# Attention section: projection units reordered and spread over the head loop, per-weight load semaphores, shorter prologue

A Trainium2 kernel in raw Bass, reviewed for correctness before it was run.

## The reference

~~~python
import numpy as np
import jax
import jax.numpy as jnp
def _softmax(x, axis=-1):
    return jax.nn.softmax(x, axis=axis)
def _gelu(x):
    return jax.nn.gelu(x, approximate=True)
def _silu(x):
    return jax.nn.silu(x)
def _sigmoid(x):
    return jax.nn.sigmoid(x)
def _layernorm(x, axis=-1, eps=1e-05):
    m = jnp.mean(x, axis=axis, keepdims=True)
    v = jnp.var(x, axis=axis, keepdims=True)
    return (x - m) / jnp.sqrt(v + eps)
def _scatter_add(tgt, idx, src, axis=0):
    return tgt.at[idx].add(src)
def _segment_sum(src, seg, n):
    return jax.ops.segment_sum(src, seg, n)
kernel_name = 'mk_macaron_d1_jaxref_r8_1ba0fc'
def setup_inputs(seed: int=0):
    np.random.seed(seed)
    _w = jnp.asarray
    def _L0_attn_setup():
        import jax, jax.numpy as jnp
        import numpy as np
        DIM = 128
        HEADS = 16
        DIM_HEAD = 64
        INNER = HEADS * DIM_HEAD
        EPS = 1e-10
        def safe_softmax(s):
            m = jnp.max(s, axis=-1, keepdims=True)
            e = jnp.exp(s - m)
            return e / (jnp.sum(e, axis=-1, keepdims=True) + EPS)
        key = jax.random.key(seed)
        ks = jax.random.split(key, 6)
        B, N = (4, 256)
        x = jax.random.normal(ks[0], (B, N, DIM), dtype=jnp.float32)
        s_in = 1.0 / np.sqrt(DIM)
        s_inner = 1.0 / np.sqrt(INNER)
        Wq = jax.random.uniform(ks[1], (INNER, DIM), jnp.float32, -s_in, s_in)
        Wk = jax.random.uniform(ks[2], (INNER, DIM), jnp.float32, -s_in, s_in)
        Wv = jax.random.uniform(ks[3], (INNER, DIM), jnp.float32, -s_in, s_in)
        Wo = jax.random.uniform(ks[4], (DIM, INNER), jnp.float32, -s_inner, s_inner)
        bo = jax.random.uniform(ks[5], (DIM,), jnp.float32, -s_inner, s_inner)
        return {'x': x, 'Wq': Wq, 'Wk': Wk, 'Wv': Wv, 'Wo': Wo, 'bo': bo}
    _L0_attn_in = _L0_attn_setup()
    def _L0_ffn_setup():
        import jax, jax.numpy as jnp
        import numpy as np
        TOP_K = 8
        key = jax.random.key(seed)
        k0, k1, k2, k3, k4 = jax.random.split(key, 5)
        B, S, D, E, F = (4, 256, 128, 64, 96)
        scale = 0.02
        return {'hidden_states': jax.random.normal(k0, (B, S, D), dtype=jnp.float32), 'gate_w': jax.random.normal(k1, (E, D), dtype=jnp.float32) * scale, 'gate_proj': jax.random.normal(k2, (E, D, F), dtype=jnp.float32) * scale, 'up_proj': jax.random.normal(k3, (E, D, F), dtype=jnp.float32) * scale, 'down_proj': jax.random.normal(k4, (E, F, D), dtype=jnp.float32) * scale}
    _L0_ffn_in = _L0_ffn_setup()
    _d = {'L0_attn_x': _L0_attn_in['x'], 'L0_attn_Wq': _L0_attn_in['Wq'], 'L0_attn_Wk': _L0_attn_in['Wk'], 'L0_attn_Wv': _L0_attn_in['Wv'], 'L0_attn_Wo': _L0_attn_in['Wo'], 'L0_attn_bo': _L0_attn_in['bo'], 'L0_ffn_gate_w': _L0_ffn_in['gate_w'], 'L0_ffn_gate_proj': _L0_ffn_in['gate_proj'], 'L0_ffn_up_proj': _L0_ffn_in['up_proj'], 'L0_ffn_down_proj': _L0_ffn_in['down_proj']}
    _x0 = _d['L0_attn_x']
    _d['L0_attn_x'] = jax.random.normal(jax.random.fold_in(jax.random.key(seed), 1), (16, 256, 128), dtype=_x0.dtype)
    del _x0
    return _d
def reference(L0_attn_x, L0_attn_Wq, L0_attn_Wk, L0_attn_Wv, L0_attn_Wo, L0_attn_bo, L0_ffn_gate_w, L0_ffn_gate_proj, L0_ffn_up_proj, L0_ffn_down_proj):
    def _L0_attn_ref(x, Wq, Wk, Wv, Wo, bo):
        import jax, jax.numpy as jnp
        import numpy as np
        DIM = 128
        HEADS = 16
        DIM_HEAD = 64
        INNER = HEADS * DIM_HEAD
        EPS = 1e-10
        def safe_softmax(s):
            m = jnp.max(s, axis=-1, keepdims=True)
            e = jnp.exp(s - m)
            return e / (jnp.sum(e, axis=-1, keepdims=True) + EPS)
        B, N, _ = x.shape
        scale = DIM_HEAD ** (-0.5)
        def split_heads(t):
            return t.reshape(B, N, HEADS, DIM_HEAD).transpose(0, 2, 1, 3)
        q = split_heads(x @ Wq.T)
        k = split_heads(x @ Wk.T)
        v = split_heads(x @ Wv.T)
        sim = jnp.einsum('bhid,bhjd->bhij', q, k) * scale
        attn = safe_softmax(sim)
        out = jnp.einsum('bhij,bhjd->bhid', attn, v)
        out = out.transpose(0, 2, 1, 3).reshape(B, N, INNER)
        return out @ Wo.T + bo
    def _L0_ffn_ref(hidden_states, gate_w, gate_proj, up_proj, down_proj):
        import jax, jax.numpy as jnp
        import numpy as np
        TOP_K = 8
        B, S, D = hidden_states.shape
        E = gate_w.shape[0]
        x = hidden_states.reshape(-1, D)
        T = x.shape[0]
        logits = x @ gate_w.T
        probs = jax.nn.softmax(logits, axis=-1)
        top_w, top_i = jax.lax.top_k(probs, TOP_K)
        top_w = top_w / jnp.sum(top_w, axis=-1, keepdims=True)
        cw = jnp.zeros((T, E), dtype=x.dtype).at[jnp.arange(T)[:, None], top_i].add(top_w)
        def step(acc, params):
            wg, wu, wd, w_e = params
            h = jax.nn.silu(x @ wg) * (x @ wu)
            return (acc + h @ wd * w_e[:, None], None)
        acc0 = jnp.zeros_like(x)
        out, _ = jax.lax.scan(step, acc0, (gate_proj, up_proj, down_proj, cw.T))
        return out.reshape(B, S, D)
    x = L0_attn_x
    x = x + 0.5 * _L0_ffn_ref(_layernorm(x, axis=-1), L0_ffn_gate_w, L0_ffn_gate_proj, L0_ffn_up_proj, L0_ffn_down_proj)
    x = x + _L0_attn_ref(_layernorm(x, axis=-1), L0_attn_Wq, L0_attn_Wk, L0_attn_Wv, L0_attn_Wo, L0_attn_bo)
    x = x + 0.5 * _L0_ffn_ref(_layernorm(x, axis=-1), L0_ffn_gate_w, L0_ffn_gate_proj, L0_ffn_up_proj, L0_ffn_down_proj)
    return x
_drawn_inputs = setup_inputs
def setup_inputs(seed=0):
    import zlib
    import numpy as np
    out = dict(_drawn_inputs(seed))
    spreads = {}
    factors = {'L0_attn_Wq': 4.633,
     'L0_attn_Wk': 4.598,
     'L0_attn_bo': 2.804,
     'L0_ffn_gate_w': 8.0,
     'L0_ffn_gate_proj': 8.0,
     'L0_ffn_up_proj': 8.0,
     'L0_ffn_down_proj': 8.0}
    for name, (base, spread) in spreads.items():
        noise = np.random.default_rng([zlib.crc32(name.encode()), seed]).standard_normal(out[name].shape)
        drawn = base * np.exp(spread * noise) if base else spread * noise
        out[name] = jnp.asarray(drawn.astype(out[name].dtype))
    for name, factor in factors.items():
        out[name] = (out[name] * factor).astype(out[name].dtype)
    return out
~~~

## The kernel before

This version passed the check below.

Parts that the change does not touch are left out, as marked.

~~~python
import concourse.bass as bass
from concourse import mybir
from contextlib import ExitStack
FP32 = mybir.dt.float32
FP32R = mybir.dt.float32r
ALU = mybir.AluOpType
ACT = mybir.ActivationFunctionType
AX = mybir.AxisListType
P = 128
D = 128
BATCH, SEQ = 16, 256
E, F, TOP_K = 64, 96, 8
HEADS, DH = 16, 64
INNER = HEADS * DH
LN_EPS, SOFTMAX_EPS = 1e-5, 1e-10
TILES = BATCH * SEQ // P
BT = 4
NB = BT * P
BLOCKS = TILES // BT
GE = 4
GROUPS = E // GE
FS = P // GE
CPG = F // FS
CHUNKS = GROUPS * CPG
GW = CPG * P
UNROLL = 2
GPL = 2
LAG = 3
PAIR_CHUNKS = UNROLL * CHUNKS
STATS_AT, NORM_AT, TURN_AT, SPLIT_AT, LOGIT_AT, SHIFT_AT = 3, 6, 9, 11, 14, 17
EXP_AT, PROB_AT, TOP_AT, PICK_AT, WEIGHT_AT, WTURN_AT, WCOPY_AT = 19, 22, 25, 28, 31, 34, 36
PAIRS = HEADS // 2
PROB_SLOTS = 4
def macaron_block(nc, x, wq, wk, wv, wo, bo, gate_w, gate_proj, up_proj, down_proj, out):
# ... lines 35 to 37 left out
    with ctx:
        def sb(name, shape, dt=FP32, scope=ctx):
            return scope.enter_context(nc.sbuf_tensor(name, shape, dt))
        def sem(name):
            return ctx.enter_context(nc.semaphore(name))
        def weight_parts(name, scope=ctx):
            hi = sb(f"{name}_hi", [P, GROUPS, GW], FP32R, scope)
            with nc.sbuf_tensor(f"{name}_raw", [P, GROUPS, GW], FP32) as raw:
# ... lines 46 to 97 left out
        bank = [ctx.enter_context(nc.psum_tensor(f"bank{i}", [P, 512], FP32)) for i in range(8)]
# ... lines 99 to 104 left out
        def feed_forward(block, ph, loads):
            def s(name):
                return sem(f"{name}{ph}")
            NW = len(loads)
            WAYS = [[s(f"weight_in{g}_{m}_") for m in range(NW)] for g in range(GROUPS // GPL)]
# ... lines 110 to 121 left out
            SPLITS = [(g, m) for g in range(GROUPS) for m in range(NW)]
            EARLY = 2 * NW
# ... lines 124 to 136 left out
            @block.sync
            def _(sp):
                if ph == 0:
                    sp.dma_start(xs[:, 0:BT, :].rearrange("p (b s) d -> p b (s d)", s=2), x_v[:, 0:2, :]).then_inc(first_x_in, 16)
                for g in range(GROUPS // GPL):
                    for m, (view, raw, _hi, _lo) in enumerate(loads):
                        some = slice(g * GPL, (g + 1) * GPL)
                        sp.dma_start(raw[:, some, :], view[:, some, :]).then_inc(WAYS[g][m], 16)
                    if ph == 0 and g == 0:
                        sp.dma_start(xs[:, BT:TILES, :].rearrange("p (b s) d -> p b (s d)", s=2), x_v[:, 2:BATCH, :]).then_inc(x_in, 16)
                if ph == 1:
                    with sp.Fori(0, BLOCKS) as i:
                        sp.wait_ge(x_added, i + 1)
                        sp.dma_start(out_v[:, bass.ds(2 * i, 2), :],
                                     xs[:, bass.ds(BT * i, BT), :].rearrange("p (b s) d -> p b (s d)", s=2)).then_inc(x_out, 16)
                    sp.wait_ge(x_out, 16 * BLOCKS)
            @block.gpsimd
            def _(pool):
# ... lines 155 to 171 left out
                def body(i, first):
                    for c, blk, k in positions():
# ... lines 174 to 178 left out
                        nc.gpsimd.tensor_tensor(h_lo[:, c % LAG, :], act_buf[:, c % 3, :], h_hi[:, c % LAG, :].bitcast(FP32),
                                                ALU.subtract).then_inc(lo_done, 1)
                over_pairs(pool, body)
            @block.scalar
            def _(act):
                if ph == 0:
                    act.dma_start(rw[:, :], gate_w).then_inc(small_in, 16)
                def high_part(n):
                    g, m = SPLITS[n]
                    _view, raw, hi, _lo = loads[m]
                    act.wait_ge(WAYS[g // GPL][m], 16)
                    nc.scalar.activation(hi[:, g, :], raw[:, g, :], ACT.Copy).then_inc(weight_hi, 1)
                def exp_of(count):
                    act.wait_ge(shifted, count)
                    nc.scalar.activation(probs[:, :, :], rest[:, :, :], ACT.Exp).then_inc(exp_done, 1)
                def take_yT(down):
                    act.wait_ge(down_done, down)
                    nc.scalar.activation(yT[:, :], y_ps[:, :], ACT.Copy).then_inc(yT_done, 1)
                for n in range(EARLY):
                    high_part(n)
                exp_of(1)
                def high_h(i, c, reused):
                    act.wait_ge(h_done, i * PAIR_CHUNKS + c + 1)
                    if reused:
                        act.wait_ge(down_done, i * PAIR_CHUNKS + c + 1 - LAG)
                    nc.scalar.activation(h_hi[:, c % LAG, :], act_buf[:, c % 3, :], ACT.Copy).then_inc(hi_done, 1)
                def body(i, first):
                    for c, blk, k in positions():
                        act.wait_ge(gate_done, i * PAIR_CHUNKS + c + 1)
                        if not first or c >= 3:
                            act.wait_ge(lo_done, i * PAIR_CHUNKS + c - 2)
                        nc.scalar.activation(act_buf[:, c % 3, :], gate_ps[c % 2][:, :], ACT.Silu).then_inc(silu_done, 1)
                        if not first or c >= 1:
# ... lines 212 to 223 left out
            def _(pe):
# ... lines 225 to 254 left out
                def gate_up(i, c, first):
# ... lines 256 to 263 left out
                    split_product(gate_ps[c % 2][:, :], gate_hi[:, G, a:b], gate_lo[:, G, a:b],
                                  xnT_hi[:, blk, :], xnT_lo[:, blk, :], True, True).then_inc(gate_done, 1)
                    if not first or c >= 3:
                        pe.wait_ge(h_done, i * PAIR_CHUNKS + c - 2)
                    split_product(up_ps[c % 3][:, :], up_hi[:, G, a:b], up_lo[:, G, a:b],
                                  xnT_hi[:, blk, :], xnT_lo[:, blk, :], True, True).then_inc(up_done, 1)
                def spread_weights(i, c, first):
                    blk, G = c // CHUNKS, c % CHUNKS // CPG
                    if G == 0:
                        pe.wait_ge(wT_ready, i * UNROLL + blk + 1)
                    if not first or c >= 1:
                        pe.wait_ge(scaled, i * PAIR_CHUNKS + c)
                    nc.tensor.matmul(w_ps[:, :], spread[:, G, :], wT[:, blk, :],
                                     start=True, stop=True).then_inc(spread_done, 1)
                def down(i, d, first, taken):
                    kd = d % CHUNKS
                    G, a, b = kd // CPG, (kd % CPG) * P, (kd % CPG + 1) * P
                    pe.wait_ge(lo_done, i * PAIR_CHUNKS + d + 1)
                    if kd % CPG == 0:
                        split_weights(first, d // CHUNKS, G, NW - 1)
                    if taken is not None:
                        pe.wait_ge(yT_done, taken)
                    split_product(y_ps[:, :], down_hi[:, G, a:b], down_lo[:, G, a:b],
                                  h_hi[:, d % LAG, :], h_lo[:, d % LAG, :], kd == 0, kd == CHUNKS - 1).then_inc(down_done, 1)
                def body(i, first):
                    for c, blk, k in positions():
                        if first and c == 0:
                            for ahead in range(LAG):
                                gate_up(i, ahead, first)
                            turn_rows(weights_ready, 2, weights_turned)
                            pe.wait_ge(spread_made, 3)
                        if not first or c >= LAG:
                            gate_up(i, c, first)
                        if k % CPG == 0:
                            spread_weights(i, c, first)
                        before = i * UNROLL + blk
                        if not first or c >= LAG:
                            down(i, c - LAG, first, before if block_before(first, blk, k) else None)
                        if block_before(first, blk, k):
                            turn_y(before, before + 1)
# ... lines 304 to 311 left out
                for d in range(BLOCKS * CHUNKS - LAG, BLOCKS * CHUNKS):
                    down(0, d, False, None)
                turn_y(BLOCKS, BLOCKS + 1)
            @block.vector
            def _(dve):
                if ph == 0:
                    dve.wait_ge(small_in, 16)
                    nc.vector.tensor_copy(rw_hi[:, :], rw[:, :]).then_inc(rw_split, 1)
                    dve.wait_ge(rw_split, 1)
                    nc.vector.tensor_tensor(rw_lo[:, :], rw[:, :], rw_hi[:, :].bitcast(FP32), ALU.subtract).then_inc(rw_split, 1)
                    dve.wait_ge(first_x_in, 16)
                    dve.wait_ge(consts, 4)
                CHAIN = 2 + 5 + 7
                def over_experts(a):
                    return a.unsqueeze(2).broadcast_to([P, BT, E])
                def stage(k, tile0, done, nth, slot):
                    def step(ins, n):
# ... lines 329 to 339 left out
                    if k == NORM_AT:
                        dve.wait_ge(rstd_ready, nth)
                        for t in range(BT):
                            last = nc.vector.tensor_scalar(rows[:, t, :], xs[:, bass.ds(tile0 + t, 1), :].rearrange("p a d -> p (a d)"),
                                                           mean_var[:, t, 0:1], rstd[:, t:t + 1], ALU.subtract, ALU.mult)
                        last.then_inc(xn_ready, 1)
                    if k == SPLIT_AT:
                        dve.wait_ge(xn_turned, nth)
                        step(nc.vector.tensor_copy(xnT_hi[:, slot, :], aux[:, :]), 3)
                        nc.vector.tensor_tensor(xnT_lo[:, slot, :], aux[:, :], xnT_hi[:, slot, :].bitcast(FP32),
                                                ALU.subtract).then_inc(xnT_ready, 1)
                    lg = aux[:, 0:BT * E].rearrange("p (t e) -> p t e", e=E)
                    if k == SHIFT_AT:
                        dve.wait_ge(logits_done, nth)
                        step(nc.vector.tensor_reduce(col[:, 0, :], lg, AX.X, ALU.max), 4)
                        nc.vector.tensor_tensor(rest[:, :, :], lg, over_experts(col[:, 0, :]), ALU.subtract).then_inc(shifted, 1)
                    if k == PROB_AT:
                        dve.wait_ge(exp_done, nth)
                        step(nc.vector.tensor_reduce(col[:, 1, :], probs[:, :, :], AX.X, ALU.add), 5)
                        step(nc.vector.reciprocal(col[:, 2, :], col[:, 1, :]), 6)
                        nc.vector.tensor_tensor(probs[:, :, :], probs[:, :, :], over_experts(col[:, 2, :]), ALU.mult).then_inc(chain, 1)
                    if k == TOP_AT:
                        dve.wait_ge(chain, done + 7)
# ... lines 363 to 374 left out
                    if k == WEIGHT_AT:
                        step(nc.vector.tensor_scalar(col[:, 5, :], col[:, 4, :], -0.5, None, ALU.mult), 12)
                        step(nc.vector.scalar_tensor_tensor(out=rest[:, :, :], in0=rest[:, :, :], scalar=0.0, in1=probs[:, :, :],
                                                            op0=ALU.max, op1=ALU.subtract), 13)
                        nc.vector.tensor_tensor(probs[:, :, :], rest[:, :, :], over_experts(col[:, 5, :]), ALU.mult).then_inc(chain, 1)
                        dve.wait_ge(chain, done + CHAIN)
                        hi = rows[:, :, 0:E].bitcast(FP32R)
                        nc.vector.tensor_copy(hi, probs[:, :, :]).then_inc(weights_ready, 1)
                        dve.wait_ge(weights_ready, 2 * nth - 1)
                        nc.vector.tensor_tensor(rows[:, :, E:2 * E].bitcast(FP32R), probs[:, :, :], rows[:, :, 0:E],
                                                ALU.subtract).then_inc(weights_ready, 1)
                    if k == WCOPY_AT:
                        dve.wait_ge(weights_turned, nth)
                        nc.vector.tensor_copy(wT[:, slot, :], aux[:, :]).then_inc(wT_ready, 1)
                STAGES = (STATS_AT, NORM_AT, SPLIT_AT, SHIFT_AT, PROB_AT, TOP_AT, PICK_AT, WEIGHT_AT, WCOPY_AT)
# ... lines 390 to 393 left out
                def low_part(n):
                    g, m = SPLITS[n]
                    _view, raw, hi, lo = loads[m]
                    dve.wait_ge(weight_hi, n + 1)
                    nc.vector.tensor_tensor(lo[:, g, :], raw[:, g, :], hi[:, g, :].bitcast(FP32), ALU.subtract).then_inc(weight_lo, 1)
                for k in STAGES:
                    stage(k, 0, 0, 1, 0)
                    if k == NORM_AT and ph == 0:
                        for n in range(2):
                            low_part(n)
                    if k == SPLIT_AT:
                        for n in range(2 if ph == 0 else 0, EARLY):
                            low_part(n)
                if ph == 0:
                    dve.wait_ge(x_in, 16)
                def body(i, first):
                    for c, blk, k in positions():
# ... lines 411 to 413 left out
                        if c % CPG == 0:
                            dve.wait_ge(spread_done, i * (PAIR_CHUNKS // CPG) + c // CPG + 1)
                        nc.vector.tensor_tensor(buf, buf, w_ps[:, :], ALU.mult).then_inc(scaled, 1)
                        dve.wait_ge(scaled, at)
                        dve.wait_ge(up_done, at)
                        nc.vector.tensor_tensor(buf, buf, up_ps[c % 3][:, :], ALU.mult).then_inc(h_done, 1)
                        if first:
                            for n in splits_at(c):
                                low_part(n)
                        before = i * UNROLL + blk
                        if k in STAGES:
                            stage(k, (before + 1) * BT, (before + 1) * CHAIN, before + 2, 1 - blk)
                        if block_before(first, blk, k):
                            add_y(before, (before - 1) * BT)
                over_pairs(dve, body)
                add_y(BLOCKS, (BLOCKS - 1) * BT)
        def attention(block):
            weights_in, ones_made = sem("attn_weights_in"), sem("ones_made")
            w_hi_done, w_lo_done, qk_hi_done, projected = sem("w_hi_done"), sem("w_lo_done"), sem("qk_hi_done"), sem("projected")
            chain, var_ready, rstd_ready, xn_ready = sem("a_chain"), sem("a_var_ready"), sem("a_rstd_ready"), sem("a_xn_ready")
            xn_turned, xnT_hi_done, xnT_ready, unit_done = sem("a_xn_turned"), sem("a_xnT_hi_done"), sem("a_xnT_ready"), sem("unit_done")
            unit_taken = sem("unit_taken")
            scores_done, max_done, exp_done, sum_ready, inv_ready, scaled = (
                sem("scores_done"), sem("max_done"), sem("a_exp_done"), sem("sum_ready"), sem("inv_ready"), sem("a_scaled"))
            prob_turned, probT_ready, context_done, ctxT_ready = (sem("prob_turned"), sem("probT_ready"),
                                                                  sem("context_done"), sem("ctxT_ready"))
            added = sem("a_added")
            turn_ps, unit_ps, ctx_ps, out_ps = bank[4:8]
            UNITS = ([("qk", p) for p in range(6)] + [("v", (0, 0)), ("qk", 6), ("v", (1, 0)), ("qk", 7),
                                                       ("v", (0, 1)), ("v", (1, 1))])
            NU = len(UNITS)
            AHEAD = 4
            EXP_AHEAD = 3
            SCALED_AHEAD = 2
            w_staged = [prob[:, 0:2, :, :].rearrange("p a b c -> p (a b c)"), prob[:, 2:4, :, :].rearrange("p a b c -> p (a b c)"),
                        probT[:, 0:2, :, :].rearrange("p a b c -> p (a b c)")]
            W_SCALE = [DH ** -0.5, 1.0, 1.0]
            def unit_bank(u, first):
                return turn_ps if first and u % 2 else unit_ps
            def score_ps(h):
                return bank[h % 4]
            def later(b, h):
                return (b, h) if h < HEADS else (b + 1, h - HEADS)
            @block.sync
            def _(sp):
                for a, b in zip(w_staged, (wq, wk, wv)):
                    sp.dma_start(a, b).then_inc(weights_in, 16)
                for a, b in ((wo_s[:, :, :], wo),):
                    sp.dma_start(a, b).then_inc(weights_in, 16)
                sp.dma_start(bias_row[:, :], bo).then_inc(weights_in, 16)
            @block.gpsimd
            def _(pool):
                nc.gpsimd.memset(ones_row[:, :], 1.0).then_inc(ones_made, 1)
                def rstd_of(n):
                    pool.wait_ge(var_ready, n + 1)
                    nc.gpsimd.tensor_tensor(rstd[:, 0:2], var_eps[:, 0:2], neg_half[:, 0:2], ALU.pow).then_inc(rstd_ready, 1)
                rstd_of(0)
                rstd_of(1)
                with pool.Fori(0, BATCH) as b:
                    rstd_of(b + 2)
            @block.tensor
            def _(pe):
                def turn_xn(n, first):
                    pe.wait_ge(xn_ready, n + 1)
                    if not first:
                        pe.wait_ge(unit_taken, n * NU)
                    for s in range(2):
                        last = nc.tensor.transpose(unit_ps[:, s * P:(s + 1) * P], a_rows[:, s, :], ident[:, :])
                    last.then_inc(xn_turned, 1)
                def unit(n, u, first=False):
                    what, w = UNITS[u]
                    unit_ps = unit_bank(u, first)
                    if u == 0:
                        pe.wait_ge(xnT_ready, n + 1)
                    elif first:
                        if u >= 2:
                            pe.wait_ge(unit_taken, u - 1)
                    else:
                        pe.wait_ge(unit_taken, n * NU + u)
                    if what == "v":
                        s, half = w
                        a, b = slice(s * P, (s + 1) * P), slice(half * 512, (half + 1) * 512)
                        for n_part, (m_x, m_w) in enumerate(((a_xnT_hi, w_hi), (a_xnT_hi, w_lo), (a_xnT_lo, w_hi))):
                            last = nc.tensor.matmul(unit_ps[:, :], m_x[:, a], m_w[:, 2, b], start=(n_part == 0), stop=(n_part == 2))
                    else:
                        a = slice(w * P, (w + 1) * P)
                        for m in range(2):
                            for n_part, (m_w, m_x) in enumerate(((w_hi, a_xnT_hi), (w_hi, a_xnT_lo), (w_lo, a_xnT_hi))):
                                last = nc.tensor.matmul(unit_ps[:, m * SEQ:(m + 1) * SEQ], m_w[:, m, a], m_x[:, :],
                                                        start=(n_part == 0), stop=(n_part == 2))
                    last.then_inc(unit_done, 1)
                def scores(n, p, first=False):
                    pe.wait_ge(unit_taken, n * NU + UNITS.index(("qk", p)) + 1)
                    if not first:
                        pe.wait_ge(exp_done, n * HEADS + 2 * p - 2)
                    for qt in range(2):
                        for n_part, (m_q, m_k) in enumerate(((qk_hi, qk_hi), (qk_hi, qk_lo), (qk_lo, qk_hi))):
                            for hh in range(2):
                                r = slice(DH * hh, DH * hh + DH)
                                last = nc.tensor.matmul(score_ps(2 * p + hh)[:, qt * SEQ:(qt + 1) * SEQ],
                                                        m_q[r, p, 0, qt * P:(qt + 1) * P], m_k[r, p, 1, :],
                                                        start=(n_part == 0), stop=(n_part == 2))
                    last.then_inc(scores_done, 1)
                def turn(b, h):
                    pe.wait_ge(scaled, b * HEADS + h + 1)
                    if h >= 1:
                        pe.wait_ge(probT_ready, b * HEADS + h)
                    for kt in range(2):
                        for qt in range(2):
                            last = nc.tensor.transpose(turn_ps[:, kt * SEQ + qt * P:kt * SEQ + (qt + 1) * P],
                                                       prob[:, h % PROB_SLOTS, qt, kt * P:(kt + 1) * P], ident[:, :])
                    last.then_inc(prob_turned, 1)
                def context(b, p):
                    pe.wait_ge(probT_ready, b * HEADS + 2 * p + 2)
                    if p >= 1:
                        pe.wait_ge(ctxT_ready, b * PAIRS + p)
                    for kt in range(2):
                        for hh in range(2):
                            r, h = DH * hh, 2 * p + hh
                            last = nc.tensor.matmul(ctx_ps[r:r + DH, 0:SEQ], v_s[:, kt, h * DH:(h + 1) * DH],
                                                    probT[:, h % 4, kt, :], start=(kt == 0), stop=(kt == 1))
                    last.then_inc(context_done, 1)
                def project(b, p):
                    pe.wait_ge(ctxT_ready, b * PAIRS + p + 1)
                    if p == 0:
                        nc.tensor.matmul(out_ps[:, 0:2 * D].rearrange("p (s d) -> p s d", d=D), ones_row[:, :],
                                         bias_row[:, :].unsqueeze(1).broadcast_to([1, 2, D]), start=True, stop=False)
                    for s in range(2):
                        last = nc.tensor.matmul(out_ps[:, s * D:(s + 1) * D], ctxT[:, p % 2, s * P:(s + 1) * P], wo_s[:, p, :],
                                                start=False, stop=(p == PAIRS - 1 and s == 1))
                    last.then_inc(projected, 1)
                pe.wait_ge(weights_in, 16 * 5)
                pe.wait_ge(ones_made, 1)
                pe.wait_ge(w_lo_done, 3)
                turn_xn(0, True)
                for u in range(NU):
                    unit(0, u, True)
                turn_xn(1, False)
                scores(0, 0, True)
                scores(0, 1, True)
                with pe.Fori(0, BATCH) as b:
                    for t in range(PAIRS):
                        turn(b, 2 * t)
                        if t in (6, 7):
                            unit(b + 1, UNITS.index(("v", (t - 6, 0))))
                        n, h = later(b, 2 * t + AHEAD)
                        scores(n, h // 2)
                        if t == PAIRS - 1:
                            unit(b + 1, UNITS.index(("qk", t)))
                        turn(b, 2 * t + 1)
                        if t < PAIRS - 1:
                            unit(b + 1, UNITS.index(("qk", t)))
                        if t >= 1:
                            context(b, t - 1)
                        if t >= 2:
                            project(b, t - 2)
                    unit(b + 1, NU - 2)
                    context(b, PAIRS - 1)
                    project(b, PAIRS - 2)
                    unit(b + 1, NU - 1)
                    project(b, PAIRS - 1)
                    turn_xn(b + 2, False)
            @block.scalar
            def _(act):
                def take_qk(n, p, first):
                    act.wait_ge(unit_done, n * NU + UNITS.index(("qk", p)) + 1)
                    if not first:
                        act.wait_ge(scores_done, n * PAIRS + p + 1 - PAIRS)
                    nc.scalar.activation(qk_hi[:, p, :, :].rearrange("p a q -> p (a q)"), unit_bank(UNITS.index(("qk", p)), first)[:, :], ACT.Copy).then_inc(qk_hi_done, 1)
                def take_v(n, u, first):
                    s, half = UNITS[u][1]
                    act.wait_ge(unit_done, n * NU + u + 1)
                    if not first:
                        act.wait_ge(context_done, n * PAIRS - PAIRS + 4 * (half + 1))
                    if first:
                        act.wait_ge(unit_taken, u)
                    nc.scalar.activation(v_s[:, s, half * 512:(half + 1) * 512], unit_bank(u, first)[:, :], ACT.Copy).then_inc(unit_taken, 1)
                def exps(n, h, first=False):
                    act.wait_ge(max_done, n * HEADS + h + 1)
                    if not first:
                        act.wait_ge(prob_turned, n * HEADS + h + 1 - PROB_SLOTS)
                    for qt in range(2):
                        last = nc.scalar.activation(prob[:, h % PROB_SLOTS, qt, :], score_ps(h)[:, qt * SEQ:(qt + 1) * SEQ], ACT.Exp,
                                                    bias=neg_max[:, h, qt:qt + 1], accum_out=row_sum[:, h, qt:qt + 1])
                    last.then_inc(exp_done, 1)
                def take_turned(b, h):
                    act.wait_ge(prob_turned, b * HEADS + h + 1)
                    if h >= 4:
                        act.wait_ge(context_done, b * PAIRS + (h - 4) // 2 + 1)
                    nc.scalar.activation(probT[:, h % 4, :, :].rearrange("p k q -> p (k q)"), turn_ps[:, :],
                                         ACT.Copy).then_inc(probT_ready, 1)
                act.wait_ge(weights_in, 16 * 5)
                for m in range(3):
                    nc.scalar.activation(w_hi[:, m, :], w_staged[m], ACT.Copy, scale=W_SCALE[m]).then_inc(w_hi_done, 1)
                for u, (what, w) in enumerate(UNITS):
                    if what == "v":
                        take_v(0, u, True)
                    else:
                        take_qk(0, w, True)
                for h in range(EXP_AHEAD):
                    exps(0, h, True)
                with act.Fori(0, BATCH) as b:
                    for h in range(HEADS):
                        t = h // 2
                        if h == HEADS - 1:
                            take_qk(b + 1, t, False)
                        take_turned(b, h)
                        if h in (12, 14):
                            take_v(b + 1, UNITS.index(("v", (t - 6, 0))), False)
                        if h % 2 and t < PAIRS - 1:
                            take_qk(b + 1, t, False)
                        exps(*later(b, h + EXP_AHEAD), first=h + EXP_AHEAD < PROB_SLOTS)
                    take_v(b + 1, NU - 2, False)
                    take_v(b + 1, NU - 1, False)
            @block.vector
            def _(dve):
                CHAIN = 2
                def row(n, s):
                    return xs[:, bass.ds(2 * n + s, 1), :].rearrange("p a d -> p (a d)")
                def normalise(n, part):
                    if part == 0:
                        for s in range(2):
                            last = nc.vector.bn_stats(stats[:, s, :], row(n, s))
# ... lines 637 to 643 left out
                        nc.vector.tensor_scalar(var_eps[:, 0:2], mean_var[:, 0:2, 1], LN_EPS, None, ALU.add).then_inc(var_ready, 1)
                    else:
                        dve.wait_ge(rstd_ready, n + 1)
                        for s in range(2):
                            last = nc.vector.tensor_scalar(a_rows[:, s, :], row(n, s), mean_var[:, s, 0:1], rstd[:, s:s + 1],
                                                           ALU.subtract, ALU.mult)
                        last.then_inc(xn_ready, 1)
                def take_xn(n):
                    dve.wait_ge(xn_turned, n + 1)
                    nc.vector.tensor_copy(a_xnT_hi[:, :], unit_ps[:, 0:SEQ]).then_inc(xnT_hi_done, 1)
                    dve.wait_ge(xnT_hi_done, n + 1)
                    nc.vector.tensor_tensor(a_xnT_lo[:, :], unit_ps[:, 0:SEQ], a_xnT_hi[:, :].bitcast(FP32),
                                            ALU.subtract).then_inc(xnT_ready, 1)
                def low_qk(n, p, first=False):
                    dve.wait_ge(qk_hi_done, n * PAIRS + p + 1)
                    nc.vector.tensor_tensor(qk_lo[:, p, :, :].rearrange("p a q -> p (a q)"),
                                            unit_bank(UNITS.index(("qk", p)), first)[:, :],
                                            qk_hi[:, p, :, :].rearrange("p a q -> p (a q)").bitcast(FP32),
                                            ALU.subtract).then_inc(unit_taken, 1)
                def maxes(n, h):
                    dve.wait_ge(scores_done, n * PAIRS + h // 2 + 1)
                    nc.vector.tensor_reduce(neg_max[:, h, :], score_ps(h)[:, :].rearrange("p (t k) -> p t k", k=SEQ),
                                            AX.X, ALU.max, negate=True).then_inc(max_done, 1)
                def scale(n, h):
                    dve.wait_ge(exp_done, n * HEADS + h + 1)
                    nc.vector.tensor_scalar(row_inv[:, h, :], row_sum[:, h, :], SOFTMAX_EPS, None, ALU.add).then_inc(sum_ready, 1)
                    dve.wait_ge(sum_ready, n * HEADS + h + 1)
                    nc.vector.reciprocal(row_inv[:, h, :], row_inv[:, h, :]).then_inc(inv_ready, 1)
                    dve.wait_ge(inv_ready, n * HEADS + h + 1)
                    for qt in range(2):
                        last = nc.vector.tensor_scalar(prob[:, h % PROB_SLOTS, qt, :], prob[:, h % PROB_SLOTS, qt, :], row_inv[:, h, qt:qt + 1],
                                                       None, ALU.mult)
                    last.then_inc(scaled, 1)
                def take_context(b, p):
                    dve.wait_ge(context_done, b * PAIRS + p + 1)
                    if p >= 2:
                        dve.wait_ge(projected, b * PAIRS + p - 1)
                    nc.vector.tensor_copy(ctxT[:, p % 2, :], ctx_ps[:, 0:SEQ]).then_inc(ctxT_ready, 1)
                normalise(0, 0)
                normalise(0, 1)
                dve.wait_ge(weights_in, 16 * 5)
                for m in range(3):
                    dve.wait_ge(w_hi_done, m + 1)
                    nc.vector.scalar_tensor_tensor(out=w_lo[:, m, :], in0=w_staged[m], scalar=W_SCALE[m],
                                                   in1=w_hi[:, m, :].bitcast(FP32), op0=ALU.mult, op1=ALU.subtract).then_inc(w_lo_done, 1)
                take_xn(0)
                for p in range(PAIRS):
                    low_qk(0, p, True)
                normalise(1, 0)
                normalise(1, 1)
                for h in range(AHEAD):
                    maxes(0, h)
                for h in range(SCALED_AHEAD):
                    scale(0, h)
                with dve.Fori(0, BATCH) as b:
                    for h in range(HEADS):
                        t = h // 2
                        if h % 2 == 0 and t >= 2:
                            take_context(b, t - 2)
                        if h == 0:
                            take_xn(b + 1)
                        if h == HEADS - 1:
                            low_qk(b + 1, t)
                        maxes(*later(b, h + AHEAD))
                        if h % 2 and h < HEADS - 1:
                            low_qk(b + 1, t)
                        if h == HEADS - 1:
                            take_context(b, PAIRS - 2)
                        scale(*later(b, h + SCALED_AHEAD))
                        if h == 3:
                            normalise(b + 2, 0)
                        if h == 7:
                            normalise(b + 2, 1)
                    take_context(b, PAIRS - 1)
                    dve.wait_ge(projected, b * PAIRS + PAIRS)
                    here = xs[:, bass.ds(2 * b, 2), :]
                    nc.vector.tensor_tensor(here, here, out_ps[:, 0:2 * D].rearrange("p (s d) -> p s d", d=D),
                                            ALU.add).then_inc(added, 1)
        with nc.Block() as block:
            feed_forward(block, 0, [(gate_proj, gate_raw, gate_hi, gate_lo), (up_proj, up_raw, up_hi, up_lo),
                                     (down_proj, down_raw, down_hi, down_lo)])
# ... lines 725 to 728 left out
_SHAPE = (16, 256, 128)
def kernel(**inputs):
# ... lines 731 to 735 left out
    def columns(w):
        w = w.reshape(GROUPS, GE, D, CPG, FS).transpose(2, 0, 3, 1, 4)
        return w.reshape(D, GROUPS, GW)
    down = a["ffn_down_proj"].reshape(GROUPS, GE, CPG, FS, D).transpose(1, 3, 0, 2, 4).reshape(P, GROUPS, GW)
    laid = {
        "x": a["attn_x"],
        "wq": a["attn_Wq"].T, "wk": a["attn_Wk"].T, "wv": a["attn_Wv"].T,
        "wo": a["attn_Wo"].T.reshape(PAIRS, P, D).transpose(1, 0, 2),
        "bo": a["attn_bo"].reshape(1, D),
        "gate_w": a["ffn_gate_w"].T,
        "gate_proj": columns(a["ffn_gate_proj"]), "up_proj": columns(a["ffn_up_proj"]), "down_proj": down,
    }
    nc = _bacc.Bacc("TRN2", target_bir_lowering=False, num_devices=1)
    arrays, args = {}, {}
    for name, v in laid.items():
        arrays[f"in_{name}"] = v = _np.ascontiguousarray(v)
        args[name] = nc.dram_tensor(f"in_{name}", v.shape, _mybir.dt.from_np(v.dtype), kind="ExternalInput").ap()
    args["out"] = nc.dram_tensor("out_x", _SHAPE, _mybir.dt.float32, kind="ExternalOutput").ap()
    macaron_block(nc, **args)
    r = _run(nc, [arrays], core_ids=[0])
    return r.results[0]["out_x"]
~~~

## The change

The attention phase should start sooner and keep the tensor engine evenly fed. Each of Wq, Wk and Wv gets its own arrival semaphore, so the splitting and the first projections begin as soon as their weight has landed, and the first scores, maxima and exponentials run between the prologue's units. The twelve projection units of a batch are placed at chosen heads through `UNIT_AT`; the last two of a batch run in that batch's own iteration, and the transpose of the next normalised rows moves to head 3. Explicit waits before overwriting q/k and v are dropped, because the new tensor-engine order already places each unit after the last reader.

~~~diff
--- before.py
+++ after.py
@@ -427,9 +427,9 @@
                             add_y(before, (before - 1) * BT)
                 over_pairs(dve, body)
                 add_y(BLOCKS, (BLOCKS - 1) * BT)
         def attention(block):
-            weights_in, ones_made = sem("attn_weights_in"), sem("ones_made")
+            qkv_in, wo_in, ones_made = [sem(f"w{m}_in") for m in "qkv"], sem("wo_in"), sem("ones_made")
             w_hi_done, w_lo_done, qk_hi_done, projected = sem("w_hi_done"), sem("w_lo_done"), sem("qk_hi_done"), sem("projected")
             chain, var_ready, rstd_ready, xn_ready = sem("a_chain"), sem("a_var_ready"), sem("a_rstd_ready"), sem("a_xn_ready")
             xn_turned, xnT_hi_done, xnT_ready, unit_done = sem("a_xn_turned"), sem("a_xnT_hi_done"), sem("a_xnT_ready"), sem("unit_done")
             unit_taken = sem("unit_taken")
@@ -438,11 +438,15 @@
             prob_turned, probT_ready, context_done, ctxT_ready = (sem("prob_turned"), sem("probT_ready"),
                                                                   sem("context_done"), sem("ctxT_ready"))
             added = sem("a_added")
             turn_ps, unit_ps, ctx_ps, out_ps = bank[4:8]
-            UNITS = ([("qk", p) for p in range(6)] + [("v", (0, 0)), ("qk", 6), ("v", (1, 0)), ("qk", 7),
-                                                       ("v", (0, 1)), ("v", (1, 1))])
+            UNITS = [("qk", 0), ("qk", 1), ("qk", 2), ("qk", 3), ("v", (0, 0)), ("qk", 4), ("v", (1, 0)),
+                     ("qk", 5), ("qk", 6), ("v", (0, 1)), ("qk", 7), ("v", (1, 1))]
             NU = len(UNITS)
+            LATE = 10
+            TAIL = HEADS
+            UNIT_AT = {5: 0, 6: 1, 7: 2, 9: 3, 10: 4, 11: 5, 12: 6, 13: 7, 15: 8, TAIL: 9, 1: 10, 2: 11}
+            XN_AT = 3
             AHEAD = 4
             EXP_AHEAD = 3
             SCALED_AHEAD = 2
             w_staged = [prob[:, 0:2, :, :].rearrange("p a b c -> p (a b c)"), prob[:, 2:4, :, :].rearrange("p a b c -> p (a b c)"),
@@ -451,17 +455,18 @@
             def unit_bank(u, first):
                 return turn_ps if first and u % 2 else unit_ps
             def score_ps(h):
                 return bank[h % 4]
+            def unit_beside(b, h):
+                return [(b if u >= LATE else b + 1, u) for u in [UNIT_AT[h]]] if h in UNIT_AT else []
             def later(b, h):
                 return (b, h) if h < HEADS else (b + 1, h - HEADS)
             @block.sync
             def _(sp):
-                for a, b in zip(w_staged, (wq, wk, wv)):
-                    sp.dma_start(a, b).then_inc(weights_in, 16)
-                for a, b in ((wo_s[:, :, :], wo),):
-                    sp.dma_start(a, b).then_inc(weights_in, 16)
-                sp.dma_start(bias_row[:, :], bo).then_inc(weights_in, 16)
+                for a, b, arrived in zip(w_staged, (wq, wk, wv), qkv_in):
+                    sp.dma_start(a, b).then_inc(arrived, 16)
+                sp.dma_start(wo_s[:, :, :], wo).then_inc(wo_in, 16)
+                sp.dma_start(bias_row[:, :], bo).then_inc(wo_in, 16)
             @block.gpsimd
             def _(pool):
                 nc.gpsimd.memset(ones_row[:, :], 1.0).then_inc(ones_made, 1)
                 def rstd_of(n):
@@ -491,8 +496,10 @@
                     else:
                         pe.wait_ge(unit_taken, n * NU + u)
                     if what == "v":
                         s, half = w
+                        if first:
+                            pe.wait_ge(w_lo_done, 3)
                         a, b = slice(s * P, (s + 1) * P), slice(half * 512, (half + 1) * 512)
                         for n_part, (m_x, m_w) in enumerate(((a_xnT_hi, w_hi), (a_xnT_hi, w_lo), (a_xnT_lo, w_hi))):
                             last = nc.tensor.matmul(unit_ps[:, :], m_x[:, a], m_w[:, 2, b], start=(n_part == 0), stop=(n_part == 2))
                     else:
@@ -541,54 +548,54 @@
                     for s in range(2):
                         last = nc.tensor.matmul(out_ps[:, s * D:(s + 1) * D], ctxT[:, p % 2, s * P:(s + 1) * P], wo_s[:, p, :],
                                                 start=False, stop=(p == PAIRS - 1 and s == 1))
                     last.then_inc(projected, 1)
-                pe.wait_ge(weights_in, 16 * 5)
+                turn_xn(0, True)
+                pe.wait_ge(w_lo_done, 2)
+                for u in range(LATE):
+                    unit(0, u, True)
+                    if u in (1, 2):
+                        scores(0, u - 1, True)
+                pe.wait_ge(unit_taken, LATE)
+                pe.wait_ge(wo_in, 32)
                 pe.wait_ge(ones_made, 1)
-                pe.wait_ge(w_lo_done, 3)
-                turn_xn(0, True)
-                for u in range(NU):
-                    unit(0, u, True)
-                turn_xn(1, False)
-                scores(0, 0, True)
-                scores(0, 1, True)
                 with pe.Fori(0, BATCH) as b:
                     for t in range(PAIRS):
                         turn(b, 2 * t)
-                        if t in (6, 7):
-                            unit(b + 1, UNITS.index(("v", (t - 6, 0))))
+                        for n, u in unit_beside(b, 2 * t):
+                            unit(n, u)
                         n, h = later(b, 2 * t + AHEAD)
                         scores(n, h // 2)
+                        turn(b, 2 * t + 1)
                         if t == PAIRS - 1:
-                            unit(b + 1, UNITS.index(("qk", t)))
-                        turn(b, 2 * t + 1)
-                        if t < PAIRS - 1:
-                            unit(b + 1, UNITS.index(("qk", t)))
-                        if t >= 1:
+                            context(b, t - 1)
+                        for n, u in unit_beside(b, 2 * t + 1):
+                            unit(n, u)
+                        if 2 * t + 1 == XN_AT:
+                            turn_xn(b + 1, False)
+                        if 1 <= t < PAIRS - 1:
                             context(b, t - 1)
                         if t >= 2:
                             project(b, t - 2)
-                    unit(b + 1, NU - 2)
                     context(b, PAIRS - 1)
                     project(b, PAIRS - 2)
-                    unit(b + 1, NU - 1)
+                    for n, u in unit_beside(b, TAIL):
+                        unit(n, u)
                     project(b, PAIRS - 1)
-                    turn_xn(b + 2, False)
             @block.scalar
             def _(act):
-                def take_qk(n, p, first):
-                    act.wait_ge(unit_done, n * NU + UNITS.index(("qk", p)) + 1)
-                    if not first:
-                        act.wait_ge(scores_done, n * PAIRS + p + 1 - PAIRS)
-                    nc.scalar.activation(qk_hi[:, p, :, :].rearrange("p a q -> p (a q)"), unit_bank(UNITS.index(("qk", p)), first)[:, :], ACT.Copy).then_inc(qk_hi_done, 1)
-                def take_v(n, u, first):
-                    s, half = UNITS[u][1]
+                def take_unit(n, u, first=False):
+                    what, w = UNITS[u]
                     act.wait_ge(unit_done, n * NU + u + 1)
-                    if not first:
-                        act.wait_ge(context_done, n * PAIRS - PAIRS + 4 * (half + 1))
-                    if first:
-                        act.wait_ge(unit_taken, u)
-                    nc.scalar.activation(v_s[:, s, half * 512:(half + 1) * 512], unit_bank(u, first)[:, :], ACT.Copy).then_inc(unit_taken, 1)
+                    if what == "qk":
+                        nc.scalar.activation(qk_hi[:, w, :, :].rearrange("p a q -> p (a q)"), unit_bank(u, first)[:, :],
+                                             ACT.Copy).then_inc(qk_hi_done, 1)
+                    else:
+                        s, half = w
+                        if first:
+                            act.wait_ge(unit_taken, u)
+                        nc.scalar.activation(v_s[:, s, half * 512:(half + 1) * 512], unit_bank(u, first)[:, :],
+                                             ACT.Copy).then_inc(unit_taken, 1)
                 def exps(n, h, first=False):
                     act.wait_ge(max_done, n * HEADS + h + 1)
                     if not first:
                         act.wait_ge(prob_turned, n * HEADS + h + 1 - PROB_SLOTS)
@@ -601,31 +608,27 @@
                     if h >= 4:
                         act.wait_ge(context_done, b * PAIRS + (h - 4) // 2 + 1)
                     nc.scalar.activation(probT[:, h % 4, :, :].rearrange("p k q -> p (k q)"), turn_ps[:, :],
                                          ACT.Copy).then_inc(probT_ready, 1)
-                act.wait_ge(weights_in, 16 * 5)
-                for m in range(3):
+                def high_w(m):
+                    act.wait_ge(qkv_in[m], 16)
                     nc.scalar.activation(w_hi[:, m, :], w_staged[m], ACT.Copy, scale=W_SCALE[m]).then_inc(w_hi_done, 1)
-                for u, (what, w) in enumerate(UNITS):
-                    if what == "v":
-                        take_v(0, u, True)
-                    else:
-                        take_qk(0, w, True)
-                for h in range(EXP_AHEAD):
-                    exps(0, h, True)
+                high_w(0)
+                high_w(1)
+                for u in range(LATE):
+                    take_unit(0, u, True)
+                    if u == 1:
+                        high_w(2)
+                    if 2 <= u < 2 + EXP_AHEAD:
+                        exps(0, u - 2, True)
                 with act.Fori(0, BATCH) as b:
                     for h in range(HEADS):
-                        t = h // 2
-                        if h == HEADS - 1:
-                            take_qk(b + 1, t, False)
                         take_turned(b, h)
-                        if h in (12, 14):
-                            take_v(b + 1, UNITS.index(("v", (t - 6, 0))), False)
-                        if h % 2 and t < PAIRS - 1:
-                            take_qk(b + 1, t, False)
+                        for n, u in unit_beside(b, h):
+                            take_unit(n, u)
                         exps(*later(b, h + EXP_AHEAD), first=h + EXP_AHEAD < PROB_SLOTS)
-                    take_v(b + 1, NU - 2, False)
-                    take_v(b + 1, NU - 1, False)
+                    for n, u in unit_beside(b, TAIL):
+                        take_unit(n, u)
             @block.vector
             def _(dve):
                 CHAIN = 2
                 def row(n, s):
@@ -653,8 +656,12 @@
                     nc.vector.tensor_copy(a_xnT_hi[:, :], unit_ps[:, 0:SEQ]).then_inc(xnT_hi_done, 1)
                     dve.wait_ge(xnT_hi_done, n + 1)
                     nc.vector.tensor_tensor(a_xnT_lo[:, :], unit_ps[:, 0:SEQ], a_xnT_hi[:, :].bitcast(FP32),
                                             ALU.subtract).then_inc(xnT_ready, 1)
+                def low_w(m):
+                    dve.wait_ge(w_hi_done, m + 1)
+                    nc.vector.scalar_tensor_tensor(out=w_lo[:, m, :], in0=w_staged[m], scalar=W_SCALE[m],
+                                                   in1=w_hi[:, m, :].bitcast(FP32), op0=ALU.mult, op1=ALU.subtract).then_inc(w_lo_done, 1)
                 def low_qk(n, p, first=False):
                     dve.wait_ge(qk_hi_done, n * PAIRS + p + 1)
                     nc.vector.tensor_tensor(qk_lo[:, p, :, :].rearrange("p a q -> p (a q)"),
                                             unit_bank(UNITS.index(("qk", p)), first)[:, :],
@@ -680,40 +687,40 @@
                         dve.wait_ge(projected, b * PAIRS + p - 1)
                     nc.vector.tensor_copy(ctxT[:, p % 2, :], ctx_ps[:, 0:SEQ]).then_inc(ctxT_ready, 1)
                 normalise(0, 0)
                 normalise(0, 1)
-                dve.wait_ge(weights_in, 16 * 5)
-                for m in range(3):
-                    dve.wait_ge(w_hi_done, m + 1)
-                    nc.vector.scalar_tensor_tensor(out=w_lo[:, m, :], in0=w_staged[m], scalar=W_SCALE[m],
-                                                   in1=w_hi[:, m, :].bitcast(FP32), op0=ALU.mult, op1=ALU.subtract).then_inc(w_lo_done, 1)
                 take_xn(0)
-                for p in range(PAIRS):
-                    low_qk(0, p, True)
+                low_w(0)
+                low_w(1)
+                for u in range(LATE):
+                    if UNITS[u][0] == "qk":
+                        low_qk(0, UNITS[u][1], True)
+                    if u == 1:
+                        low_w(2)
+                    if u in (1, 2):
+                        maxes(0, 2 * u - 2)
+                        maxes(0, 2 * u - 1)
                 normalise(1, 0)
-                normalise(1, 1)
-                for h in range(AHEAD):
-                    maxes(0, h)
                 for h in range(SCALED_AHEAD):
                     scale(0, h)
+                normalise(1, 1)
                 with dve.Fori(0, BATCH) as b:
                     for h in range(HEADS):
                         t = h // 2
                         if h % 2 == 0 and t >= 2:
                             take_context(b, t - 2)
-                        if h == 0:
+                        if h == XN_AT:
                             take_xn(b + 1)
-                        if h == HEADS - 1:
-                            low_qk(b + 1, t)
                         maxes(*later(b, h + AHEAD))
-                        if h % 2 and h < HEADS - 1:
-                            low_qk(b + 1, t)
+                        for n, u in unit_beside(b, h):
+                            if UNITS[u][0] == "qk":
+                                low_qk(n, UNITS[u][1])
                         if h == HEADS - 1:
                             take_context(b, PAIRS - 2)
                         scale(*later(b, h + SCALED_AHEAD))
-                        if h == 3:
+                        if h == 5:
                             normalise(b + 2, 0)
-                        if h == 7:
+                        if h == 9:
                             normalise(b + 2, 1)
                     take_context(b, PAIRS - 1)
                     dve.wait_ge(projected, b * PAIRS + PAIRS)
                     here = xs[:, bass.ds(2 * b, 2), :]
~~~

## The check

The check is the build for the chip, then a run in the instruction-level simulator with its race detector on. The run must end, and the outputs must be finite and agree with the reference within bounds. The ways it can end:

A. it passes
B. a data race: two accesses to the same memory (SBUF, PSUM or DRAM) that nothing orders, a PSUM bank conflict among them
C. a semaphore race: a wait that different increments can meet, or an increment or clear that is not ordered with a wait and can change what the wait sees
D. deadlock or hang: instructions wait on each other for ever, whether the build finds the cycle, the simulator stops, or the run times out
E. NaN or inf turns up in an output or on the way
F. wrong values: finite, but they differ from the reference by more than the check allows
G. a read of memory that was never written or still holds another tile's data, or an access out of bounds
H. the build refuses the kernel: no space, an operand or instruction that the hardware rules do not allow, or a check of the builder such as low-precision accumulation
I. the chip stops the program with an error

## The review, before the run

**Reuse of `qk_hi`, `qk_lo`, `v_s` (waits removed).** `take_unit` now waits only on `unit_done`, so the check is that PE order puts each unit after the old readers.
- PE order in trip b is: `scores(b,2)`, unit(b,10); unit(b,11), `scores(b,3)`, `turn_xn(b+1)`, context 0; `scores(b,4)`, unit(b+1,0), context 1; unit 1, `scores(b,5)`, unit 2, context 2; `scores(b,6)`, unit 3, context 3; unit 4, `scores(b,7)`, unit 5, context 4; unit 6, `scores(b+1,0)`, unit 7, context 5; `scores(b+1,1)`, context 6, unit 8; context 7, unit 9.
- Each qk p unit follows `scores(b,p)`. The closest is qk2 at head 7 after `scores(b,2)` at t=0. qk7 waits for the next trip.
- v half 0 (units 4, 6) follows context(b,3). v half 1 (unit 9 at `TAIL`, unit 11 in the next trip) follows context(b,7).
- Matmuls complete in program order (the Trainium skill, PSUM page), so `unit_done` covers these reads. The old code already relied on this with `last.then_inc`.

**Reads of v and q/k.**
- context(b,4) needs unit 11 of b. ACT takes it at h=2, and `turn_xn(b+1)` waits `unit_taken >= 12(b+1)` before any context of that trip.
- `scores(b,7)` waits 12b+11; unit 10 is taken at h=1.

**`unit_taken`, incremented by ACT and DVE.**
- In the loop each unit waits `n * NU + u`, so takes are strictly serial.
- In the prologue ACT waits `act.wait_ge(unit_taken, u)` for v (4, 6, 9). The qk unit after a v is ordered by `qk_hi_done`, which ACT raises after the v copy. The old prologue used the same pattern.
- Ten prologue takes plus two in trip 0 make 12, and 12 per trip after that.

**PSUM banks.**
- Odd prologue units use `turn_ps`. `pe.wait_ge(unit_taken, LATE)` clears it before `turn(0,0)`.
- `unit_ps` passes unit 11, `turn_xn`, `take_xn`, unit 0 through `unit_taken` and `xnT_ready`.
- Score banks keep the `exp_done` wait.
- `ctx_ps` and `out_ps` are protected by `ctxT_ready`. `project(b-1,7)` precedes context(b,0). `project(b,0)` follows `take_context(b,0)`, which DVE issues after the previous residual add.

**Staged weights in `prob` and `probT`.** This place deserves the least trust, because exponentials now run between the prologue's units.
- `exps(0,0)` overwrites the wq staging area, but waits `max_done >= 1`. DVE issues `maxes(0,0)` after `low_w(0)`, `low_w(1)` and `low_w(2)`.
- `probT` is first written after `scale(0,0)`, which is also after `low_w(2)`.
- `high_w(m)` waits its own DMA; DVE inherits that through `w_hi_done`.
- PE waits `w_lo_done` 2, then 3 for v, and `wo_in` 32, the full count of both DMAs.

**Normalised rows.** `take_xn(b+1)` at h=3 precedes `normalise(b+2,1)` at h=9, so `a_rows` has been read. `a_xnT` is rewritten only after `turn_xn(b+1)`, behind unit(b,11). `normalise` still reaches batch 17, as before, so the xs range is unchanged.

**Deadlock, prologue.**
- ACT: take 0, take 1, `high_w(2)`, take 2, `exps(0,0)`.
- DVE: low_qk 0, low_qk 1, `low_w(2)`, maxes 0 and 1.
- PE: unit 0, unit 1, `scores(0,0)` (needs `unit_taken` 1), unit 2. No cycle.

**Deadlock, loop, tightest places.**
- unit(b,11) needs `low_qk(b,7)` at DVE h=1, which needs ACT's take of unit 10 at h=1, issued before it on PE.
- context(b,7) needs `take_context(b,6)` at DVE h=15, behind `low_qk(b+1,6)`. That needs unit 8, issued before context 7.
- unit 9 needs that same `low_qk`; ACT takes unit 9 at its own tail, and `UNITS[9]` is v, so DVE has nothing to take there.
- All close.

**Rest.** Three more semaphores are allocated. Units 10 and 11 of batch 16 are never issued and never awaited. Arithmetic and parts of each product are the same.

Chances: A 88, B 4, C 2, D 2, E 0.5, F 1.5, G 0.5, H 1, I 0.5.

Forecast: A.

## The result

The version passed the check.

## Why

The change removes two explicit waits and replaces them with tensor-engine program order. `take_qk` used to wait on `scores_done`, and `take_v` on `context_done`. In the loop the new `take_unit` waits only on `act.wait_ge(unit_done, n * NU + u + 1)`. That suffices if every unit is issued after the last matmul that reads the operands it replaces.

**q and k.** In trip b, `scores(b,2)` to `scores(b,7)` stand at heads 0, 2, 4, 6, 8 and 10. The units that replace qk2 to qk6 stand at heads 7, 9, 11, 13 and 15, and the one for qk7 at head 1 of the next trip. Each of these gaps is seven heads. Scores 0 and 1 ran in the trip before, or in the prologue for batch 0. DVE's write of `qk_lo` waits on `qk_hi_done`, so it comes later still.

**v.** The margins here are much smaller. Half 0 is last read by `context(b,3)` in the t=4 pass; only `project(b,2)` and `turn(b,10)` separate it from unit 4. Half 1 is last read by `context(b,7)`, and unit 9 follows it in the tail after `project(b,6)`. With unit 9 ahead of `context(b,7)`, where the old code had its v unit, ACT could overwrite `v_s` under that context's reads. The old code had a `context_done` wait for this case. Not run.

**Late units.** Units 10 and 11 of batch b run at heads 1 and 2 of trip b. `turn_xn(b + 1)` waits for `unit_taken` 12(b+1), so both have been taken before any context of that trip. Trip 0 counts ten takes in the prologue plus these two, which is 12. Using `b + 1` for the late units would make unit 10 in trip 0 wait for `unit_taken` 22 when only ten takes have been made. Not run.

**Normalised rows.** The last reader of `a_xnT` for batch b is unit 11 at head 2. `turn_xn(b + 1)` follows it on PE, and `take_xn(b + 1)` waits for `xn_turned`. Unit 0 then waits for `xnT_ready`, so it cannot overwrite `unit_ps` before DVE has read it.

**Staged weights.** Exponentials now run between the prologue's units, and `prob` is also the staging area of wq and wk. `exps(0,0)` waits for `max_done` 1. DVE reaches `maxes(0, 0)` only after all three `low_w` calls, so each staged copy has been read. `probT`, which holds wv, is first overwritten after `turn(0,0)`, which waits for `scale(0,0)`, later still on DVE.

**Weight arrival.** Wq, Wk and Wv each have a semaphore, so a wait for 16 means that one load has landed. The two loads on `wo_in` are awaited together at 32. Keeping one shared semaphore and waiting for 16 would be unsafe. The Trainium skill's page "DMA: Bandwidth & Descriptors" says that increments from another DMA in flight can fill such a count. Not run.

**No cycle.** In the prologue, PE issues unit 1 before `scores(0,0)`. ACT takes units 0 and 1, runs `high_w(2)` and takes unit 2 before `exps(0,0)`. DVE runs `low_w(2)` before the first maxima. In the tail, `context(b,7)` needs `take_context(b,6)`, which sits behind `low_qk(b+1,6)`; that needs unit 8, issued before `context(b,7)`.

The pass confirms the whole version under the race detector. It does not show which waits were necessary, and no run with a part left out is shown. Whether the new order is faster is not shown either.

## On a chip

The removed waits now rest on matmuls completing in issue order, and the Trainium skill's page "TensorE: Matmul & The Clock Gate" states that they do. No run on a chip is shown, so real DMA arrival times, the speed of the shorter prologue and the accuracy of the activation tables there stay open.

## The review in hindsight

The forecast was right. The deciding step was to write out the PE order of a whole trip from `UNIT_AT` and place each unit against the last `scores` or `context` that reads what it replaces. That covers both removed waits at once. The review also found the aliasing of `prob` with the staged weights and followed it through `max_done` back to the three `low_w` calls.

Two statements are looser than the code. "The closest is qk2 at head 7" is a tie: qk2 to qk7 all have a gap of seven heads. The tightest reuse is in v, where unit 4 comes almost directly after `context(b,3)` and unit 9 after `context(b,7)`; the review lists both but does not point to them as the narrow places.

"In the loop each unit waits `n * NU + u`" is not true of unit 0, which waits on `xnT_ready`. Its serial place comes from the `unit_taken` wait in `turn_xn`, which the review does cite under the banks. Neither point changes the conclusion.

## What to carry to other kernels

When a change drops a wait because program order is said to cover it, list the producer engine's order over a full trip and across the back edge, find the last reader of each buffer before the instruction whose completion now guards it, and check that this engine completes its instructions in that order. When work moves into a prologue, look for staging data aliased with the buffers it writes, and follow a semaphore chain back to every reader of that staging. To act on one DMA of several in flight together as soon as it lands, give it its own semaphore, or else wait for the full count of all those in flight that share one.
